# A change to a kernel

A Trainium2 kernel in raw Bass. Each change is traced through the code before it is run; then its result is given, and at the end why.

## The inputs

From the reference program:

~~~python
kernel_name = 'mk_sandwich_d1_jaxref_r4_856e08'
~~~

The reference program's inputs, by name, type and shape:

~~~text
L0_attn_hidden_states: float32 [4, 1024, 512]
L0_attn_W_in: float32 [512, 2048]
L0_attn_b_in: float32 [2048]
L0_attn_conv_w: float32 [4, 1024]
L0_attn_conv_b: float32 [1024]
L0_attn_W_x: float32 [1024, 160]
L0_attn_W_dt: float32 [128, 1024]
L0_attn_b_dt: float32 [1024]
L0_attn_W_out: float32 [1024, 512]
L0_attn_b_out: float32 [512]
L0_attn_a_log: float32 [1024, 16]
L0_attn_d_param: float32 [1024]
L0_ffn_SU_ug: float32 [512]
L0_ffn_SU_dp: float32 [2048]
L0_ffn_Wscale_ug: float32 [4096]
L0_ffn_Wscale_dp: float32 [512]
L0_ffn_W_up: float32 [2048, 512]
L0_ffn_W_gate: float32 [2048, 512]
L0_ffn_W_down: float32 [512, 2048]
~~~

## The kernel

This version passes the check below. Parts that the changes do not touch are left out, as marked.

~~~python
import concourse.bass as bass
from concourse import mybir
from contextlib import ExitStack
F32 = mybir.dt.float32
F32R = mybir.dt.float32r
ALU = mybir.AluOpType
ACT = mybir.ActivationFunctionType
P = 128
DM, DI, NST, DTR, KC = 512, 1024, 16, 128, 4
FF = 2048
BATCH, SEQ = 4, 1024
TOK = BATCH * SEQ
EPS = 1e-5
BIG = 3.0e38
T = 256
TB = T // P
NCH = TOK // T
CPB = SEQ // T
KT = DM // P
DT = DI // P
HALO = KC - 1
def wait_first(eng, sem, value, passed):
    eng.wait_ge(sem, value)
    eng.sem_inc(passed, 1)
def mamba_block(nc, x, W, scratch_bc, x2):
    ctx = ExitStack()
    with ctx:
        def sb(name, shape, dt=F32):
            return ctx.enter_context(nc.sbuf_tensor(name, shape, dt))
        def pb(name, shape):
            return ctx.enter_context(nc.psum_tensor(name, shape, F32))
        def sem(name):
            return ctx.enter_context(nc.semaphore(name))
        w_in = sb("w_in", [P, KT, 2 * DI])
        w_x = sb("w_x", [P, DT, DTR + 2 * NST])
        w_dt = sb("w_dt", [P, DI])
# ... lines 37 to 39 left out
        ident = sb("ident", [P, P])
# ... lines 41 to 46 left out
        a_neg = sb("a_neg", [P, DT, NST])
        lim = sb("lim", [P, NCH + 1, 2])
        lim_now = sb("lim_now", [P, 2])
# ... lines 50 to 60 left out
        xnT = [sb(f"xnT{i}", [P, KT, T]) for i in range(2)]
        hid = sb("hid", [P, DT, HALO + T])
        soft_e = hid[:, :, 0:T]
        soft_w = sb("soft_w", [P, DT, T])
        conv = [sb(f"conv{i}", [P, DT, T]) for i in range(2)]
        delta = [sb(f"delta{i}", [P, DT, T]) for i in range(2)]
        gate = sb("gate", [P, DT, T])
        u = sb("u", [P, DT, T])
        dtin = soft_w[:, 0, :]
        bc = soft_w[0:TB * 2 * NST, 1, 0:P]
        bcT = [sb(f"bcT{i}", [P, P // (2 * NST), 2 * NST]) for i in range(2)]
        NBG = 2
        NG = NST // NBG
# ... lines 74 to 91 stand in the diff
        bb_in = [sem("bb_in0"), sem("bb_in1")]
        e_done = sem("e_done"); w_done = sem("w_done"); q_done = sem("q_done"); ln_done = sem("ln_done")
        lq_done = sem("lq_done"); delta_done = sem("delta_done"); u_done = sem("u_done")
        da_done = sem("da_done"); da0_raw = sem("da0_raw"); da0_done = sem("da0_done"); inject_done = sem("inject_done"); prod_done = sem("prod_done"); dbx_done = sem("dbx_done"); half_done = sem("half_done"); scan_done = sem("scan_done")
        carry_done = sem("carry_done"); h_turned = sem("h_turned"); acc_done = sem("acc_done")
        y_turned = sem("y_turned"); y_skip = sem("y_skip"); y_gated = sem("y_gated"); out_mm = sem("out_mm")
        st2_done = sem("st2_done"); mv2_done = sem("mv2_done"); veps2_done = sem("veps2_done")
        rstd2_done = sem("rstd2_done"); shift2_done = sem("shift2_done"); res_done = sem("res_done")
        z_done = sem("z_done")
        NLOAD, NLATE = 8, 6
        sp_passed, pe_passed, dve_passed, pool_passed = (sem(f"{e}_passed") for e in ("sp", "pe", "dve", "pool"))
        FRONT_UNITS = ["xT"] * KT + ["hid"] * DT + ["conv"] * DT + ["dtin", "bcT"] + ["bc"] * TB + ["dt"] * DT
        U_FRONT, U_ALL = len(FRONT_UNITS), len(FRONT_UNITS) + DT
        assert U_FRONT % 4 == 0 and U_ALL % 4 == 0
        O_XT, O_HID, O_CONV = 0, KT, KT + DT
        O_DTIN = O_CONV + DT
        O_BCT = O_DTIN + 1
# ... lines 109 to 111 left out
        def unit(c, i):
            if isinstance(c, int) and c < 0:
                return i
            return c * U_ALL + (U_FRONT + i)
        def gate_unit(c, i, has_front):
            return unit(c, i + (O_GATE if has_front else 0))
# ... lines 118 to 131 left out
        def schedule(iteration, front0, epilogue):
# ... lines 133 to 137 left out
            return pair, lambda: (iteration(NCH - 1, (NCH - 1) % 2, True, False), epilogue())
        def run(eng, iteration, front0, epilogue):
            pair, finish = schedule(iteration, front0, epilogue)
            with eng.Fori(0, (NCH - 2) // 2) as p:
# ... lines 142 to 144 left out
        def _(sp):
            sp.dma_start(xb[:, :, :], x[0, :, :].rearrange("(a p) m -> p a m", p=P)).then_inc(x_in, 16)
            w_in_dram = W["W_in"].rearrange("(k p) n -> p k n", p=P)
            for dst, src in ((ident[:, :], W["ident"]), (taps[:, :, :], W["conv_w"]), (b_in[:, :], W["b_in"]),
                             (b_conv[:, :], W["conv_b"]), (b_dt[:, :], W["b_dt"]), (d_skip[:, :], W["d_param"]),
                             (a_neg[:, :, :], W["a_log"]), (w_in[:, :, 0:DI], w_in_dram[:, :, 0:DI])):
                sp.dma_start(dst, src).then_inc(loaded, 16)
            for dst, src in ((w_x[:, :, :], W["W_x"].rearrange("(k p) n -> p k n", p=P)), (w_dt[:, :], W["W_dt"]),
                             (w_in[:, :, DI:], w_in_dram[:, :, DI:]),
# ... lines 154 to 156 left out
            def b_rows(c, g):
                sp.dma_start(bb[g % 2][:, :, :],
                             scratch_bc[bass.ds(c, 1), NBG * g:NBG * (g + 1), :].broadcast_to([P, NBG, T])
                             ).then_inc(bb_in[g % 2], 16)
            def store_bc(c1):
                wait_first(sp, m_evac, unit(c1 - 1, O_BC + TB - 1) + 1, sp_passed)
                for tb in range(TB):
                    sp.dma_start(scratch_bc[bass.ds(c1, 1), :, tb * P:(tb + 1) * P].rearrange("a n t -> (a n) t"),
                                 bc[2 * NST * tb:2 * NST * (tb + 1), :]).then_inc(bc_stored, 16)
            def first_rows(c1, g, first):
                if g == 0:
                    wait_first(sp, bc_stored, 16 * TB * (c1 + 1), sp_passed)
                if not first:
                    wait_first(sp, dbx_done, (c1 - 1) * NST + NST - NBG + NBG * g, sp_passed)
# ... lines 171 to 175 left out
            def iteration(c, par, has_back, has_front):
                if has_front:
                    if isinstance(c, int) and c == 0:
                        wait_first(sp, m_filled, KT, sp_passed)
                    elif not isinstance(c, int):
                        wait_first(sp, m_filled, unit(c - 1, O_XT + KT - 1) + 1, sp_passed)
                    sp.dma_start(xb[:, :, :], x[bass.ds(c + 1, 1), :, :].rearrange("q (a p) m -> p (q a) m", p=P)).then_inc(x_in, 16)
                def more_rows(groups):
                    for g in groups:
                        wait_first(sp, dbx_done, c * NST + NBG * (g - 1), sp_passed)
                        b_rows(c, g)
                more_rows(range(2, 4))
                if has_back:
                    if has_front:
                        wait_first(sp, m_filled, unit(c, O_XT + KT - 1) + 1, sp_passed)
                    sp.dma_start(xb[:, :, :], x[bass.ds(c - 1, 1), :, :].rearrange("q (a p) m -> p (q a) m", p=P)).then_inc(res_in, 16)
                more_rows(range(4, NG - 1))
                if has_front:
                    store_bc(c + 1)
                more_rows([NG - 1])
                if has_front:
                    first_rows(c + 1, 0, False)
                    first_rows(c + 1, 1, False)
                if has_back:
                    wait_first(sp, z_done, TB * c, sp_passed)
                    sp.dma_start(x2[bass.ds(c - 1, 1), :, :].rearrange("q (a p) m -> p (q a) m", p=P), xb[:, :, :]).then_inc(x2_stored, 16)
                    wait_first(sp, x2_stored, 16 * c, sp_passed)
            def epilogue():
                sp.dma_start(xb[:, :, :], x[NCH - 1, :, :].rearrange("(a p) m -> p a m", p=P)).then_inc(res_in, 16)
                wait_first(sp, z_done, TB * NCH, sp_passed)
                sp.dma_start(x2[NCH - 1, :, :].rearrange("(a p) m -> p a m", p=P), xb[:, :, :]).then_inc(x2_stored, 16)
                wait_first(sp, x2_stored, 16 * NCH, sp_passed)
            run(sp, iteration, front0, epilogue)
        @block.tensor
        def _(pe):
            def take(i, number):
                if i % 2 == 0 and not (isinstance(number, int) and number < 4):
# ... lines 213 to 215 left out
            def xT(c, kt, par):
# ... lines 217 to 220 left out
                for tb in range(TB):
                    mm = pe.transpose(pM[:, slot_of(O_XT + kt), tb * P:(tb + 1) * P],
                                      xb[:, tb, kt * P:(kt + 1) * P], ident[:, :])
                mm.then_inc(m_filled, 1)
            def in_proj(c, i, column, src):
                take(i, unit(c, i))
                for kt in range(KT):
                    mm = pe.matmul(pM[:, slot_of(i), :], w_in[:, kt, column:column + P], src[:, kt, :],
                                   start=(kt == 0), stop=(kt == KT - 1))
                mm.then_inc(m_filled, 1)
# ... lines 231 to 234 left out
            def conv_taps(c, dt):
# ... lines 236 to 238 left out
                for k in range(KC):
                    mm = pe.matmul(pM[:, slot_of(O_CONV + dt), :], diag[:, dt * KC + k, :], hid[:, dt, k:k + T],
                                   start=(k == 0), stop=(k == KC - 1))
                mm.then_inc(m_filled, 1)
            def x_proj(c, par):
                pe.wait_ge(conv_done, c + 2)
                take(O_DTIN, unit(c, O_DTIN))
                for dt in range(DT):
                    mm = pe.matmul(pM[:, slot_of(O_DTIN), :], w_x[:, dt, 0:DTR], conv[1 - par][:, dt, :],
                                   start=(dt == 0), stop=(dt == DT - 1))
                mm.then_inc(m_filled, 1)
            def bc_proj(c, par):
                for tb in range(TB):
                    for dt in range(DT):
                        mm = pe.matmul(pM[:, slot_of(O_BCT), tb * 2 * NST:(tb + 1) * 2 * NST],
                                       conv[1 - par][:, dt, tb * P:(tb + 1) * P], w_x[:, dt, DTR:],
                                       start=(dt == 0), stop=(dt == DT - 1))
                mm.then_inc(m_filled, 1)
            def turn_bc(c, par):
                pe.wait_ge(m_evac, unit(c, O_BCT) + 1)
                for tb in range(TB):
                    take(O_BC + tb, unit(c, O_BC + tb))
                    pe.transpose(pM[:, slot_of(O_BC + tb), 0:P], bcT[1 - par][:, :, :].rearrange("p a n -> p (a n)"),
                                 ident[:, :]).then_inc(m_filled, 1)
            def dt_proj(c, par):
                for dt in range(DT):
                    take(O_DT + dt, unit(c, O_DT + dt))
                    pe.matmul(pM[:, slot_of(O_DT + dt), :], w_dt[:, dt * P:(dt + 1) * P], dtin[:, :],
                              start=True, stop=True).then_inc(m_filled, 1)
            def gates(c, dt, par, has_front):
                n = gate_unit(c, dt, has_front)
                take(dt, n)
                for kt in range(KT):
# ... lines 272 to 287 stand in the diff
                    if j >= 2:
                        pe.wait_ge(y_skip, (c - 1) * DT + 2 * (j - 1))
                    for a in range(2):
                        for tb in range(TB):
                            mm = pe.transpose(pX[:, j % 2, a * T + tb * P:a * T + (tb + 1) * P],
                                              acc[:, tb, (2 * j + a) * P:(2 * j + a + 1) * P], ident[:, :])
                    mm.then_inc(y_turned, 1)
            def out_proj(c, steps):
                for i in steps:
                    tb, dt = divmod(i, DT + 1)
                    if i == 0:
                        pe.wait_ge(y_gated, c)
                    if dt < DT:
                        pe.matmul(pX[:, tb, :], gate[:, dt, tb * P:(tb + 1) * P], w_out[:, dt, :], start=(dt == 0), stop=False)
                    else:
# ... lines 303 to 315 stand in the diff
                        if n == 2:
                            for kt in range(KT):
                                xT(c, kt, par)
                        for dt in PE_HID.get(n, ()):
# ... lines 320 to 325 stand in the diff
                            x_proj(c, par)
                        if n == 10:
                            bc_proj(c, par)
                        if n == 11:
                            turn_bc(c, par)
                            dt_proj(c, par)
                    if has_back and n in PE_OUT and not (n == 9 and has_front):
                        out_proj(c, PE_OUT[n])
                    for dt in PE_GATES.get(n, ()):
                        gates(c, dt, par, has_front)
            def front0():
# ... lines 337 to 340 left out
                    hidden(-1, dt, 1)
                pe.wait_ge(setup_d, DT * KC)
                for dt in range(DT):
                    conv_taps(-1, dt)
                pe.wait_ge(loaded_late, 16 * NLATE)
                x_proj(-1, 1)
                bc_proj(-1, 1)
# ... lines 348 to 354 stand in the diff
                out_proj(NCH, range(TB * (DT + 1)))
            run(pe, iteration, front0, epilogue)
        @block.scalar
        def _(act):
            def full(i, number):
                act.wait_ge(m_filled, number + (2 if i % 2 == 0 else 1))
            def xT(c, par):
# ... lines 362 to 364 left out
            def hidden(c, dt, par):
                if dt == 0:
                    act.wait_ge(halo_done, c + 2)
# ... lines 368 to 370 left out
            def conv_out(c, dt, par):
                if dt == 0 and not (isinstance(c, int) and c < 1):
# ... lines 373 to 379 left out
            def x_proj(c, par):
                full(O_DTIN, unit(c, O_DTIN))
                if not (isinstance(c, int) and c < 0):
                    act.wait_ge(delta_done, c + 1)
                act.activation(dtin[:, :], pM[:, O_DTIN % 4, :], ACT.Copy).then_inc(m_evac, 1)
                full(O_BCT, unit(c, O_BCT))
                act.activation(bcT[1 - par][:, 0:TB, :],
                               pM[:, O_BCT % 4, 0:TB * 2 * NST].rearrange("p (a n) -> p a n", a=TB), ACT.Copy).then_inc(m_evac, 1)
            def turn_bc(c):
                for tb in range(TB):
                    rows = slice(tb * 2 * NST, (tb + 1) * 2 * NST)
                    full(O_BC + tb, unit(c, O_BC + tb))
                    act.activation(bc[rows, :], pM[rows, (O_BC + tb) % 4, 0:P], ACT.Copy).then_inc(m_evac, 1)
            def dt_proj(c, par):
                for dt in range(DT):
                    full(O_DT + dt, unit(c, O_DT + dt))
                    act.activation(delta[1 - par][:, dt, :], pM[:, (O_DT + dt) % 4, :], ACT.Identity,
                                   bias=b_dt[:, dt:dt + 1]).then_inc(m_evac, 1)
            def soft_abs(c, par):
                act.wait_ge(m_evac, unit(c, O_DT + DT - 1) + 1)
                act.activation(soft_e, delta[1 - par][:, :, :], ACT.Abs).then_inc(e_done, 1)
            def soft_exp(c):
                act.wait_ge(e_done, 2 * (c + 1) + 1)
                act.activation(soft_e, soft_e, ACT.Exp, scale=-1.0).then_inc(e_done, 1)
            def soft_ln(c):
                act.wait_ge(q_done, c + 2)
                act.activation(soft_w[:, :, :], soft_w[:, :, :], ACT.Ln).then_inc(ln_done, 1)
# ... lines 407 to 420 stand in the diff
                full(dt, gate_unit(c, dt, has_front))
                act.activation(gate[:, dt, :], pM[:, dt % 4, :], ACT.Identity,
                               bias=b_in[:, DT + dt:DT + dt + 1]).then_inc(m_evac, 1)
            def late_gates(c, has_front, which):
                for dt in which:
                    gates(c, dt, has_front)
                if which and which[-1] == DT - 1:
                    act.wait_ge(m_evac, gate_unit(c, DT - 1, has_front) + 1)
                    act.activation(gate[:, :, :], gate[:, :, :], ACT.Silu).then_inc(gate_done, 1)
            def iteration(c, par, has_back, has_front):
# ... lines 431 to 437 stand in the diff
                        gates(c, dt, has_front)
                    if has_front:
                        for dt in ACT_HID_MID.get(n, ()):
                            hidden(c, dt, par)
                        for dt in ACT_CONV_MID.get(n, ()):
# ... lines 443 to 449 stand in the diff
                        gates(c, dt, has_front)
                    if has_front:
                        if n == 3:
                            xT(c, par)
                        for dt in ACT_HID_END.get(n, ()):
                            hidden(c, dt, par)
                        for dt in ACT_CONV_END.get(n, ()):
# ... lines 457 to 469 left out
            def front0():
                act.wait_ge(loaded, 16 * NLOAD)
                act.activation(a_neg[:, :, :], a_neg[:, :, :], ACT.Exp).then_inc(setup_a, 1)
# ... lines 473 to 486 left out
            def epilogue():
                late_gates(NCH - 1, False, range(DT))
            run(act, iteration, front0, epilogue)
        @block.vector
        def _(dve):
# ... lines 492 to 494 left out
                    dve.bn_stats(stats[:, tb, :], xb[:, tb, :]).then_inc(stats_done, 1)
                for tb in range(TB):
                    wait_first(dve, stats_done, TB * (c + 1) + tb + 1, dve_passed)
                    dve.bn_aggr(mv[:, tb, :], stats[:, tb, :]).then_inc(mv_done, 1)
            def norm(c):
                dve.wait_ge(rstd_done, c + 2)
                for tb in range(TB):
# ... lines 502 to 510 stand in the diff
                dve.tensor_scalar(hid[:, :, 0:HALO], hid[:, :, T:T + HALO], lim_now[:, 0:1], lim_now[:, 1:2],
                                  ALU.max, ALU.min).then_inc(halo_done, 1)
            def soft_q(c):
                dve.wait_ge(w_done, c + 2)
                dve.scalar_tensor_tensor(soft_e, soft_w[:, :, :], -1.0, soft_e, ALU.add, ALU.subtract).then_inc(q_done, 1)
            def soft_end(c, par):
                dve.wait_ge(ln_done, c + 2)
                dve.tensor_tensor(soft_w[:, :, :], soft_w[:, :, :], soft_e, ALU.subtract).then_inc(lq_done, 1)
# ... lines 519 to 557 stand in the diff
                    for a in range(2):
                        dt = 2 * j + a
                        dve.scalar_tensor_tensor(conv[1 - par][:, dt, :], conv[1 - par][:, dt, :], d_skip[:, dt:dt + 1],
                                                 pX[:, j % 2, a * T:(a + 1) * T], ALU.mult, ALU.add).then_inc(y_skip, 1)
            def out_stats(c, tb):
                dve.wait_ge(out_mm, TB * (c - 1) + tb + 1)
                dve.bn_stats(stats2[:, tb, :], pX[:, tb, :]).then_inc(st2_done, 1)
                wait_first(dve, st2_done, TB * (c - 1) + tb + 1, dve_passed)
                dve.bn_aggr(mv2[:, tb, :], stats2[:, tb, :]).then_inc(mv2_done, 1)
            def out_norm(c):
                dve.wait_ge(rstd2_done, c)
                dve.wait_ge(res_in, 16 * c)
                for tb in range(TB):
                    dve.scalar_tensor_tensor(shift2[:, tb:tb + 1], mv2[:, tb, 0:1], -1.0, rstd2[:, tb:tb + 1],
                                             ALU.mult, ALU.mult).then_inc(shift2_done, 1)
                for tb in range(TB):
                    dve.wait_ge(shift2_done, TB * (c - 1) + tb + 1)
                    dve.tensor_scalar(xb[:, tb, :], xb[:, tb, :], shift2[:, tb:tb + 1], None, ALU.add).then_inc(res_done, 1)
                for tb in range(TB):
                    dve.wait_ge(res_done, TB * (c - 1) + tb + 1)
                    dve.scalar_tensor_tensor(xb[:, tb, :], pX[:, tb, :], rstd2[:, tb:tb + 1], xb[:, tb, :],
                                             ALU.mult, ALU.add).then_inc(z_done, 1)
            def iteration(c, par, has_back, has_front):
# ... lines 581 to 599 stand in the diff
                        out_norm(c)
                    if has_front and n == 12:
                        soft_q(c)
# ... lines 603 to 609 stand in the diff
                dve.wait_ge(loaded, 16 * NLOAD)
                for dt in range(DT):
                    for k in range(KC):
                        dve.tensor_scalar(diag[:, dt * KC + k, :], ident[:, :], taps[:, dt, k:k + 1], None,
                                          ALU.mult).then_inc(setup_d, 1)
                dve.wait_ge(setup_a, 1)
                dve.tensor_scalar(a_neg[:, :, :], a_neg[:, :, :], -1.0, None, ALU.mult).then_inc(setup_d, 1)
# ... lines 617 to 623 stand in the diff
                out_norm(NCH)
            run(dve, iteration, front0, epilogue)
        @block.gpsimd
        def _(pool):
            def rsqrt(c, which):
                m, ve, r, sm, sv, sr = ((mv, veps, rstd, mv_done, veps_done, rstd_done),
                                        (mv2, veps2, rstd2, mv2_done, veps2_done, rstd2_done))[which]
                wait_first(pool, sm, TB * (c + 1), pool_passed)
                pool.tensor_scalar(ve[:, :], m[:, :, 1], EPS, 1.0, ALU.add, ALU.mult).then_inc(sv, 1)
                pool.wait_ge(sv, c + 1)
                pool.tensor_tensor(r[:, :], ve[:, :], half[:, :], ALU.pow).then_inc(sr, 1)
            def make_u(c, par, i):
                tiles = slice(i * DT // 2, (i + 1) * DT // 2)
                if i == 0:
                    pool.wait_ge(delta_done, c + 2)
# ... lines 639 to 644 stand in the diff
                rows = bb[g % 2][:, n % NBG:n % NBG + 1, :].broadcast_to([P, tiles.stop - tiles.start, T])
                pool.tensor_tensor(dbx[n % 2][:, tiles, :], u[:, tiles, :], rows, ALU.mult).then_inc(done if first else prod_done, 1)
                if first:
                    return
                if save_count is not None:
                    pool.wait_ge(carry_done, save_count)
                    pool.tensor_tensor(da0[:, n, :], da0[:, n, :], carry[:, n, :], ALU.mult).then_inc(inject_done, 1)
                    pool.wait_ge(inject_done, save_count)
                pool.wait_ge(prod_done, count)
                pool.tensor_tensor(dbx[n % 2][:, tiles, 0], dbx[n % 2][:, tiles, 0], da0[:, n, tiles], ALU.add).then_inc(done, 1)
            def first_product(c, par, i):
# ... lines 656 to 662 stand in the diff
                    pool.wait_ge(da0_done, c + 1)
                product(c, 0, slice(i * DT // 2, (i + 1) * DT // 2), (half_done, dbx_done)[i],
                        (c - 1) * (NST + 1) + i + 1, (c - 1) * NST + 1 if i == 0 else None)
            def b_times_u(c, n, par):
# ... lines 667 to 674 stand in the diff
                if not (isinstance(c, int) and c == -1):
                    pool.wait_ge(dbx_done, NST * (c + 1))
                if isinstance(c, int) and c == -1:
                    pool.wait_ge(setup_d, DT * KC + 1)
                pool.tensor_tensor(da0[:, :, :], a_neg[:, :, :].rearrange("p d n -> p n d"),
                                   delta[1 - par][:, :, 0:1].rearrange("p d a -> p a d").broadcast_to([P, NST, DT]),
                                   ALU.mult).then_inc(da0_raw, 1)
            def one_plus_e(c):
                pool.wait_ge(e_done, 2 * (c + 2))
                wait_first(pool, bc_stored, 16 * TB * (c + 2), pool_passed)
                pool.tensor_scalar(soft_w[:, :, :], soft_e, 1.0, 1.0, ALU.add, ALU.mult).then_inc(w_done, 1)
            def gating(c, par):
                pool.wait_ge(y_skip, DT * c)
                pool.wait_ge(gate_done, c)
                pool.tensor_tensor(gate[:, :, :], conv[1 - par][:, :, :], gate[:, :, :], ALU.mult).then_inc(y_gated, 1)
            def iteration(c, par, has_back, has_front):
                first_product(c, par, 1)
# ... lines 692 to 697 stand in the diff
                        gating(c, par)
                    if has_front and n == 13:
                        one_plus_e(c)
                if has_front:
                    decay0(c, par)
                    first_product(c + 1, 1 - par, 0)
                if has_back:
# ... lines 705 to 719 stand in the diff
                first_product(0, 0, 0)
            def epilogue():
                gating(NCH, NCH % 2)
                rsqrt(NCH - 1, 1)
            run(pool, iteration, front0, epilogue)
HT = FF // P
T2 = 512
# ... lines 727 to 731 left out
def hadamard_block(nc, W, scratch_w):
    ctx = ExitStack()
    with ctx:
        def sb(name, shape, dt=F32):
            return ctx.enter_context(nc.sbuf_tensor(name, shape, dt))
        def sem(name):
            return ctx.enter_context(nc.semaphore(name))
# ... lines 739 to 764 left out
        before = [sum(len(s) for _, s in JOBS[:j]) for j in range(len(JOBS) + 1)]
# ... lines 766 to 793 left out
        def butterflies(eng, j, s, mine):
# ... lines 795 to 804 left out
            if mine == "plus":
                eng.tensor_tensor(d0, s0, s1, ALU.add)
# ... lines 807 to 810 left out
        def _(dve):
            dve.wait_ge(small_in, 64)
            dve.tensor_scalar(su_ug[:, :], su_ug[:, :], float(DM) ** -0.5, None, ALU.mult).then_inc(su_done, 1)
            dve.tensor_scalar(su_dp[:, :], su_dp[:, :], float(FF) ** -0.5, None, ALU.mult).then_inc(su_done, 1)
# ... lines 815 to 817 left out
            for t in range(TILES):
# ... lines 819 to 821 left out
                dve.scalar_tensor_tensor(scaled[i // GROUP % NS][:, t % GROUP, :], ps[i % 4][:, :], su_dp[:, t:t + 1],
                                         wscale[:, :], ALU.mult, ALU.mult).then_inc(down_evac, 1)
# ... lines 824 to 840 left out
        def _(act):
            act.wait_ge(su_done, 2)
            for i in range(2 * TILES):
# ... lines 844 to 846 left out
                act.activation(scaled[i // GROUP % NS][:, t % GROUP, :], ps[i % 4][:, :], ACT.Copy,
                               scale=su_ug[:, t // 4:t // 4 + 1]).then_inc(evac, 1)
def ffn_block(nc, x2, W, scratch_w, scratch_part, out):
    ctx = ExitStack()
    with ctx:
        def sb(name, shape, dt=F32):
            return ctx.enter_context(nc.sbuf_tensor(name, shape, dt))
        def pb(name):
            return ctx.enter_context(nc.psum_tensor(name, [P, T2], F32))
        def sem(name):
            return ctx.enter_context(nc.semaphore(name))
# ... lines 858 to 867 left out
        ident = sb("ident2", [P, P])
# ... lines 869 to 872 left out
        pT = [pb(f"pT{i}") for i in range(2)]
        pg = [pb(f"pg{i}") for i in range(2)]
        pu = [pb(f"pu{i}") for i in range(2)]
        po = [pb(f"po{i}") for i in range(2)]
# ... lines 877 to 886 left out
        sp_passed, dve_passed, pool_passed = (sem(f"f_{e}_passed") for e in ("sp", "dve", "pool"))
# ... lines 888 to 910 left out
        def ck_is(ck, value):
            return isinstance(ck, int) and ck == value
# ... lines 913 to 921 left out
        def _(sp):
            sp.dma_start(ident[:, :], W["ident"]).then_inc(small_in, 16)
            sp.dma_start(scale_ug[:, :], W["Wscale_ug"]).then_inc(small_in, 16)
            def load_xs(chunk, step_no):
                if not (isinstance(step_no, int) and step_no == 0):
                    wait_first(sp, xT_filled, KT * step_no, sp_passed)
                sp.dma_start(xs[:, :, :], x2[bass.ds(chunk, 1), :, :].rearrange("c (a p) m -> p (c a) m", p=P)).then_inc(xs_in, 16)
            def step(half_no, ck, base, more):
# ... lines 930 to 934 left out
                rows = lambda t: t[bass.ds(ck, 1), :, :].rearrange("c (a p) m -> p (c a) m", p=P)
# ... lines 936 to 938 left out
                else:
                    if not (isinstance(ck, int) and ck == 0):
# ... lines 941 to 949 left out
        def _(pool):
# ... lines 951 to 959 left out
            def rsqrt(count, m, ve, r, m_sem, v_sem, r_sem):
                wait_first(pool, m_sem, TB2 * count, pool_passed)
                pool.tensor_scalar(ve[:, :, 0], m[:, :, 1], EPS, 1.0, ALU.add, ALU.mult).then_inc(v_sem, 1)
# ... lines 963 to 966 left out
            def first(step_no):
# ... lines 968 to 983 left out
            run(pool, first, step)
        @block.tensor
        def _(pe):
            pe.wait_ge(small_in, 32)
            def turn_x(step_no, tiles):
                pe.wait_ge(xn_done, TB2 * (step_no + 1))
                for kt in tiles:
                    if kt >= 2:
                        pe.wait_ge(x_lo, KT * step_no + kt - 1)
                    for tb in range(TB2):
                        mm = pe.transpose(pT[kt % 2][:, tb * P:(tb + 1) * P], xs[:, tb, kt * P:(kt + 1) * P], ident[:, :])
                    mm.then_inc(xT_filled, 1)
            PASSES = ((0, 0), (0, 1), (1, 0))
            def step(half_no, ck, base, more):
                i = ck + base
                pe.wait_ge(x_lo, KT * (i + 1))
                for ft in range(FT):
                    for bank, which, freed, filled in ((pg, 1, silu_done, gate_mm), (pu, 0, p_done, up_mm)):
# ... lines 1002 to 1005 left out
                        elif ck_is(ck, 0) and ft == 0:
                            pe.wait_ge(w_lo, half_no * PIECES + UG)
                        for kt in range(KT):
                            for n, (a, b) in enumerate(PASSES):
                                lo = which * FH + ft * P
                                mm = pe.matmul(bank[ft % 2][:, :], wug[a][:, kt, lo:lo + P], xT[b][:, kt, :],
                                               start=(kt == 0 and n == 0), stop=(kt == KT - 1 and n == len(PASSES) - 1))
                        mm.then_inc(filled, 1)
# ... lines 1014 to 1017 left out
                for tb in range(TB2):
                    if more and tb == 1:
                        turn_x(i + 1, range(2, KT))
                    if tb == 0 and not (isinstance(i, int) and i == 0):
                        pe.wait_ge(o_evac, TB2 * i)
                    elif tb >= 2:
                        pe.wait_ge(o_evac, TB2 * i + tb - 1)
                    for ft in range(FT):
                        if tb == 0:
                            pe.wait_ge(p_lo, FT * i + ft + 1)
                        for n, (a, b) in enumerate(PASSES):
                            mm = pe.matmul(po[tb % 2][:, :], prod[a][:, ft, tb * P:(tb + 1) * P], wd[b][:, ft, :],
                                           start=(ft == 0 and n == 0), stop=(ft == FT - 1 and n == len(PASSES) - 1))
                    mm.then_inc(down_mm, 1)
            run(pe, lambda step_no: turn_x(step_no, range(KT)), step)
        @block.scalar
        def _(act):
# ... lines 1035 to 1048 left out
            def step(half_no, ck, base, more):
                i = ck + base
                for ft in range(FT):
# ... lines 1052 to 1056 left out
                    act.activation(s_gate[ft % 2][:, :], pg[ft % 2][:, :], ACT.Silu,
                                   scale=scale_ug[:, HT + f:HT + f + 1]).then_inc(silu_done, 1)
                    act.wait_ge(p_done, FT * i + ft + 1)
                    if ft == 0 and not (isinstance(i, int) and i == 0):
# ... lines 1061 to 1065 left out
                if half_no == 0:
                    for tb in range(TB2):
                        act.wait_ge(down_mm, TB2 * i + tb + 1)
                        if tb == 0 and not (isinstance(i, int) and i == 0):
# ... lines 1070 to 1073 left out
        def _(dve):
# ... lines 1075 to 1087 left out
            def norm(step_no):
                dve.wait_ge(rstd_done, step_no + 1)
                for tb in range(TB2):
                    dve.tensor_scalar(xs[:, tb, :], xs[:, tb, :], mv[:, tb, 0:1], rstd[:, tb, :],
                                      ALU.subtract, ALU.mult).then_inc(xn_done, 1)
# ... lines 1093 to 1101 left out
            def step(half_no, ck, base, more):
                i = ck + base
                for ft in range(FT):
# ... lines 1105 to 1110 left out
                    dve.scalar_tensor_tensor(p[ft % 2][:, :], pu[ft % 2][:, :], scale_ug[:, f:f + 1], s_gate[ft % 2][:, :],
                                             ALU.mult, ALU.mult).then_inc(p_done, 1)
# ... lines 1113 to 1122 left out
                if half_no:
                    for tb in range(TB2):
# ... lines 1125 to 1127 left out
                        dve.tensor_tensor(part[:, tb, :], po[tb % 2][:, :], part[:, tb, :], ALU.add).then_inc(o_evac, 1)
# ... lines 1129 to 1134 left out
                    for tb in range(TB2):
                        dve.tensor_scalar(part[:, tb, :], part[:, tb, :], omv[:, tb, 0:1], orstd[:, tb, :],
                                          ALU.subtract, ALU.mult).then_inc(o_normed, 1)
                    for tb in range(TB2):
                        dve.wait_ge(o_normed, TB2 * ck + tb + 1)
                        dve.tensor_tensor(res[:, tb, :], res[:, tb, :], part[:, tb, :], ALU.add).then_inc(o_done, 1)
# ... lines 1141 to 1145 left out
def kernel(**inputs):
# ... lines 1147 to 1156 left out
    for name in _INS:
# ... lines 1158 to 1161 left out
        elif short == "a_log":
            a = a.reshape(DT, P, NST).transpose(1, 0, 2)
        elif short in ("W_up", "W_gate", "W_down"):
            a = a.T
        elif short in by_partition:
            a = a.reshape(-1, P).T
        give(short, a)
    give("ident", np.eye(P, dtype=np.float32))
# ... lines 1170 to 1175 left out
    scratch_bc = nc.dram_tensor("scratch_bc", (NCH, 2 * NST, T), F32, kind="Internal").ap()
    x = W["hidden_states"].rearrange("b l m -> (b l) m").rearrange("(c t) m -> c t m", t=T)
# ... lines 1178 to 1182 left out
    mamba_block(nc, x, W, scratch_bc, x2.rearrange("(c t) m -> c t m", t=T))
# ... lines 1184 to 1187 left out
~~~

## The check

Each version is built for the chip and then run in the instruction-level simulator with its race detector on. The run must end, and the outputs must be finite and agree with the reference within bounds. A version can fail by a data race, a semaphore race, a deadlock, NaN or inf, wrong values, a read of memory that it has not written, or a refusal by the build. The simulator fills memory that was never written with NaN and refuses most reads of bytes that still belong to an earlier tile.

## Change 1, to the kernel above

~~~diff
--- before.py
+++ after.py
@@ -74,18 +74,19 @@
         bb = [sb(f"bb{i}", [P, NBG, T]) for i in range(2)]
         dbx = [sb(f"dbx{i}", [P, DT, T]) for i in range(2)]
         h = [sb(f"h{i}", [P, DT, T]) for i in range(2)]
-        da = sb("da", [P, DT, T])
         carry = sb("carry", [P, NST, DT])
         da0 = sb("da0", [P, NST, DT])
         acc = sb("acc", [P, TB, DI])
-        hT = [pb(f"hT{i}", [P, DI]) for i in range(2)]
+        NQ, DQ = 4, DT // 4
+        hT = pb("hT", [P, DI])
+        da = [pb(f"decay{i}", [P, DQ, T]) for i in range(2)]
         pM = pb("pM", [P, 4, T])
         pX = pb("pX", [P, 2, DM])
         loaded = sem("loaded"); loaded_late = sem("loaded_late"); setup_d = sem("setup_d"); setup_p = sem("setup_p"); setup_a = sem("setup_a")
         x_in = sem("x_in"); res_in = sem("res_in"); x2_stored = sem("x2_stored")
         stats_done = sem("stats_done"); mv_done = sem("mv_done"); veps_done = sem("veps_done")
         rstd_done = sem("rstd_done"); xn_done = sem("xn_done")
-        halo_done = sem("halo_done"); lim_done = sem("lim_done")
+        da_zeroed = sem("da_zeroed"); halo_done = sem("halo_done"); lim_done = sem("lim_done")
         m_filled = sem("m_filled"); m_evac = sem("m_evac")
         conv_done = sem("conv_done"); gate_done = sem("gate_done")
         bc_stored = sem("bc_stored")
@@ -272,16 +273,15 @@
                     mm = pe.matmul(pM[:, slot_of(dt), :], w_in[:, kt, DI + dt * P:DI + (dt + 1) * P], xnT[par][:, kt, :],
                                    start=(kt == 0), stop=(kt == KT - 1))
                 mm.then_inc(m_filled, 1)
-            def turn_h(c, n):
-                for tb in range(TB):
-                    i = TB * n + tb
-                    if tb == 0:
-                        pe.wait_ge(scan_done, c * (NST * 2) + 2 * (n + 1))
-                    if not (isinstance(c, int) and c == 0 and i < 2):
-                        pe.wait_ge(acc_done, c * (NST * TB) + i - 1)
-                    for dt in range(DT):
-                        mm = pe.transpose(hT[i % 2][:, dt * P:(dt + 1) * P], h[n % 2][:, dt, tb * P:(tb + 1) * P], ident[:, :])
-                    mm.then_inc(h_turned, 1)
+            def turn_h(c, n, tb):
+                i = TB * n + tb
+                if tb == 0:
+                    pe.wait_ge(scan_done, c * (NST * NQ) + NQ * (n + 1))
+                if not (isinstance(c, int) and c == 0 and i < 1):
+                    pe.wait_ge(acc_done, c * (NST * TB) + i)
+                for dt in range(DT):
+                    mm = pe.transpose(hT[:, dt * P:(dt + 1) * P], h[n % 2][:, dt, tb * P:(tb + 1) * P], ident[:, :])
+                mm.then_inc(h_turned, 1)
             def turn_y(c):
                 pe.wait_ge(acc_done, c * (NST * TB))
                 for j in range(DT // 2):
@@ -303,13 +303,13 @@
                         pe.matmul(pX[:, tb, :], ones[:, :], b_out[:, :], start=False, stop=True).then_inc(out_mm, 1)
             def iteration(c, par, has_back, has_front):
                 for n in range(NST):
+                    if has_back and n == 1:
+                        turn_y(c)
                     if n:
-                        turn_h(c, n - 1)
+                        turn_h(c, n - 1, 0)
                     elif has_back:
-                        turn_h(c - 1, NST - 1)
+                        turn_h(c - 1, NST - 1, 0)
                     if has_back:
-                        if n == 1:
-                            turn_y(c)
                         for dt in PE_GATES_LATE.get(n, ()):
                             gates(c - 1, dt, 1 - par, True)
                     if has_front:
@@ -320,6 +320,11 @@
                             hidden(c, dt, par)
                         for dt in PE_CONV.get(n, ()):
                             conv_taps(c, dt)
+                    if n:
+                        turn_h(c, n - 1, 1)
+                    elif has_back:
+                        turn_h(c - 1, NST - 1, 1)
+                    if has_front:
                         if n == 9:
                             if has_back:
                                 out_proj(c, PE_OUT[n])
@@ -348,7 +353,8 @@
                 turn_bc(-1, 1)
                 dt_proj(-1, 1)
             def epilogue():
-                turn_h(NCH - 1, NST - 1)
+                for tb in range(TB):
+                    turn_h(NCH - 1, NST - 1, tb)
                 for dt in sum(PE_GATES_LATE.values(), ()):
                     gates(NCH - 1, dt, (NCH - 1) % 2, False)
                 turn_y(NCH)
@@ -407,14 +413,18 @@
             def first_decay(c):
                 act.wait_ge(da0_raw, c + 2)
                 act.activation(da0[:, :, :], da0[:, :, :], ACT.Exp).then_inc(da0_done, 1)
-            def exps(c, n, par, hf):
-                if n == 0 and hf == 0:
-                    act.wait_ge(delta_done, c + 1)
-                if not (isinstance(c, int) and c == 0 and n == 0):
-                    act.wait_ge(scan_done, c * (NST * 2) + 2 * n + hf - 1)
-                for dt in range(hf * DT // 2, (hf + 1) * DT // 2):
-                    e = act.activation(da[:, dt, 1:], delta[par][:, dt, 1:], ACT.Exp, scale=a_neg[:, dt, n:n + 1])
-                e.then_inc(da_done, 1)
+            def exps(c, n, par, quarters):
+                for q in quarters:
+                    if n == 0 and q == 0:
+                        act.wait_ge(delta_done, c + 1)
+                    if isinstance(c, int) and c == 0 and n == 0 and q < 2:
+                        act.wait_ge(da_zeroed, 2)
+                    else:
+                        act.wait_ge(scan_done, c * (NST * NQ) + NQ * n + q - 1)
+                    for j in range(DQ):
+                        dt = DQ * q + j
+                        e = act.activation(da[q % 2][:, j, 1:], delta[par][:, dt, 1:], ACT.Exp, scale=a_neg[:, dt, n:n + 1])
+                    e.then_inc(da_done, 1)
             def gates(c, dt, has_front):
                 if dt == 0 and not (isinstance(c, int) and c == 0):
                     act.wait_ge(out_mm, TB * c)
@@ -431,7 +441,7 @@
                 for n in range(NST):
                     if n == 0 and not (isinstance(c, int) and c == 0):
                         first_decay(c - 1)
-                    exps(c, n, par, 0)
+                    exps(c, n, par, (0, 1))
                     if has_back:
                         late_gates(c - 1, True, ACT_GATES_LATE_MID.get(n, ()))
                     for dt in ACT_GATES_MID.get(n, ()):
@@ -443,7 +453,7 @@
                             conv_out(c, dt, par)
                         if n == 12:
                             turn_bc(c)
-                    exps(c, n, par, 1)
+                    exps(c, n, par, (2, 3))
                     if has_back:
                         late_gates(c - 1, True, ACT_GATES_LATE_END.get(n, ()))
                     for dt in ACT_GATES_END.get(n, ()):
@@ -502,9 +512,6 @@
                     dve.tensor_scalar(xb[:, tb, :], xb[:, tb, :], mv[:, tb, 0:1], rstd[:, tb:tb + 1],
                                       ALU.subtract, ALU.mult).then_inc(xn_done, 1)
             def halo(c):
-                if not (isinstance(c, int) and c < 1):
-                    dve.wait_ge(carry_done, c * NST)
-                dve.tensor_copy(lim_now[:, :], lim[:, bass.ds(c + 1, 1), :].rearrange("p a b -> p (a b)")).then_inc(lim_done, 1)
                 dve.wait_ge(lim_done, c + 2)
                 if not (isinstance(c, int) and c < 0):
                     dve.wait_ge(m_evac, unit(c - 1, O_DT + DT - 1) + 1)
@@ -519,39 +526,33 @@
                 dve.wait_ge(lq_done, c + 2)
                 dve.scalar_tensor_tensor(delta[1 - par][:, :, :], delta[1 - par][:, :, :], 0.0, soft_w[:, :, :],
                                          ALU.max, ALU.add).then_inc(delta_done, 1)
-            def scans(c, n):
-                if n:
-                    dve.wait_ge(dbx_done, c * NST + n + 1)
-                if not (isinstance(c, int) and c == 0 and n < 2):
-                    dve.wait_ge(h_turned, c * (NST * TB) + TB * (n - 1))
-                    dve.wait_ge(carry_done, c * NST + n - 1)
-                for hf in range(2):
-                    tiles = slice(hf * DT // 2, (hf + 1) * DT // 2)
-                    row = lambda t: t[:, tiles, :].rearrange("p d t -> p (d t)")
-                    dve.wait_ge(da_done, c * (NST * 2) + 2 * n + hf + 1)
-                    if n == 0:
-                        dve.wait_ge(*((half_done, c + 1) if hf == 0 else (dbx_done, c * NST + 1)))
-                    dve.tensor_tensor_scan(row(h[n % 2]), row(da), row(dbx[n % 2]), 0.0,
+            def scan_pair(c, n, first):
+                if first == 0:
+                    if n:
+                        dve.wait_ge(dbx_done, c * NST + n + 1)
+                    if not (isinstance(c, int) and c == 0 and n < 2):
+                        dve.wait_ge(h_turned, c * (NST * TB) + TB * (n - 1))
+                        dve.wait_ge(carry_done, c * NST + n - 1)
+                if n == 0:
+                    dve.wait_ge(*((half_done, c + 1) if first == 0 else (dbx_done, c * NST + 1)))
+                for q in range(first, first + 2):
+                    tiles = slice(q * DQ, (q + 1) * DQ)
+                    row = lambda t: t.rearrange("p d t -> p (d t)")
+                    dve.wait_ge(da_done, c * (NST * NQ) + NQ * n + q + 1)
+                    dve.tensor_tensor_scan(row(h[n % 2][:, tiles, :]), row(da[q % 2][:, :, :]), row(dbx[n % 2][:, tiles, :]), 0.0,
                                            ALU.mult, ALU.add).then_inc(scan_done, 1)
-            def save(c, n):
-                dve.wait_ge(scan_done, c * (NST * 2) + 2 * (n + 1))
-                if not (isinstance(c, int) and c == 0):
-                    dve.wait_ge(dbx_done, c * NST + n + 1)
-                dve.tensor_scalar(carry[:, n, :], h[n % 2][:, :, T - 1], lim_now[:, 1:2], lim_now[:, 0:1],
-                                  ALU.min, ALU.max).then_inc(carry_done, 1)
-            def add_h(c, n, par):
-                for tb in range(TB):
-                    i = TB * n + tb
-                    cn = bcT[par][:, tb, NST + n:NST + n + 1]
-                    dve.wait_ge(h_turned, c * (NST * TB) + i + 1)
-                    if n == 0:
-                        if not (isinstance(c, int) and c == 0):
-                            dve.wait_ge(y_turned, (DT // 2) * c)
-                        dve.tensor_scalar(acc[:, tb, :], hT[i % 2][:, :], cn, None, ALU.mult).then_inc(acc_done, 1)
-                    else:
-                        dve.wait_ge(acc_done, c * (NST * TB) + i - TB + 1)
-                        dve.scalar_tensor_tensor(acc[:, tb, :], hT[i % 2][:, :], cn, acc[:, tb, :],
-                                                 ALU.mult, ALU.add).then_inc(acc_done, 1)
+            def add_h(c, n, par, tb):
+                i = TB * n + tb
+                cn = bcT[par][:, tb, NST + n:NST + n + 1]
+                dve.wait_ge(h_turned, c * (NST * TB) + i + 1)
+                if n == 0:
+                    if not (isinstance(c, int) and c == 0):
+                        dve.wait_ge(y_turned, (DT // 2) * c)
+                    dve.tensor_scalar(acc[:, tb, :], hT[:, :], cn, None, ALU.mult).then_inc(acc_done, 1)
+                else:
+                    dve.wait_ge(acc_done, c * (NST * TB) + i - TB + 1)
+                    dve.scalar_tensor_tensor(acc[:, tb, :], hT[:, :], cn, acc[:, tb, :],
+                                             ALU.mult, ALU.add).then_inc(acc_done, 1)
             def skip(c, par):
                 for j in range(DT // 2):
                     dve.wait_ge(y_turned, (DT // 2) * (c - 1) + j + 1)
@@ -581,19 +582,22 @@
                 for n in range(NST):
                     if n == 1 and has_front:
                         norm_stats(c)
-                    if has_back and n == 0:
-                        add_h(c - 1, NST - 1, 1 - par)
-                        save(c - 1, NST - 1)
-                    if n == 0 and has_front:
+                    if n == 2 and has_front:
                         halo(c)
-                    scans(c, n)
+                    scan_pair(c, n, 0)
                     if n == 2 and has_front:
                         norm(c)
                     if has_back and n == 1:
                         skip(c, par)
                     if n:
-                        add_h(c, n - 1, par)
-                        save(c, n - 1)
+                        add_h(c, n - 1, par, 0)
+                    elif has_back:
+                        add_h(c - 1, NST - 1, 1 - par, 0)
+                    scan_pair(c, n, 2)
+                    if n:
+                        add_h(c, n - 1, par, 1)
+                    elif has_back:
+                        add_h(c - 1, NST - 1, 1 - par, 1)
                     if has_back and n in (13, 14):
                         out_stats(c, n - 13)
                     if has_back and n == 15:
@@ -603,7 +607,9 @@
                     if has_front and n == 13:
                         soft_end(c, par)
             def front0():
-                dve.wait_ge(setup_p, 7 + NCH // CPB + 1)
+                dve.wait_ge(setup_p, 6 + NCH // CPB + 1)
+                for t in da:
+                    dve.memset(t[:, :, 0:1], 0.0).then_inc(da_zeroed, 1)
                 norm_stats(-1)
                 halo(-1)
                 norm(-1)
@@ -617,7 +623,8 @@
                 soft_q(-1)
                 soft_end(-1, 1)
             def epilogue():
-                add_h(NCH - 1, NST - 1, (NCH - 1) % 2)
+                for tb in range(TB):
+                    add_h(NCH - 1, NST - 1, (NCH - 1) % 2, tb)
                 skip(NCH, NCH % 2)
                 for tb in range(TB):
                     out_stats(NCH, tb)
@@ -639,6 +646,18 @@
                     if not (isinstance(c, int) and c < 0):
                         pool.wait_ge(dbx_done, NST * (c + 1))
                 pool.tensor_tensor(u[:, tiles, :], delta[par][:, tiles, :], conv[par][:, tiles, :], ALU.mult).then_inc(u_done, 1)
+            def set_lim(c):
+                if not (isinstance(c, int) and c < 0):
+                    wait_first(pool, carry_done, c * NST, pool_passed)
+                pool.tensor_copy(lim_now[:, :], lim[:, bass.ds(c + 1, 1), :].rearrange("p a b -> p (a b)")).then_inc(lim_done, 1)
+            def save(c, n):
+                if n == 0:
+                    pool.wait_ge(lim_done, c + 2)
+                if not (isinstance(c, int) and c == 0):
+                    pool.wait_ge(dbx_done, c * NST + n + 1)
+                wait_first(pool, scan_done, c * (NST * NQ) + NQ * (n + 1), pool_passed)
+                pool.tensor_scalar(carry[:, n, :], h[n % 2][:, :, T - 1], lim_now[:, 1:2], lim_now[:, 0:1],
+                                   ALU.min, ALU.max).then_inc(carry_done, 1)
             def product(c, n, tiles, done, count, save_count):
                 g = n // NBG
                 first = isinstance(c, int) and c == 0
@@ -656,7 +675,7 @@
                 if i == 0:
                     pool.wait_ge(bb_in[0], 16 * ((NG // 2) * c + 1))
                     if not (isinstance(c, int) and c == 0):
-                        pool.wait_ge(scan_done, (c - 1) * (NST * 2) + 2 * (NST - 1))
+                        save(c - 1, NST - 2)
                 make_u(c - 1, par, i)
                 pool.wait_ge(u_done, 2 * c + i + 1)
                 if i == 0 and not (isinstance(c, int) and c == 0):
@@ -667,8 +686,10 @@
                 g = n // NBG
                 if n % NBG == 0:
                     pool.wait_ge(bb_in[g % 2], 16 * ((NG // 2) * c + g // 2 + 1))
-                if not (isinstance(c, int) and c == 0 and n < 2):
-                    pool.wait_ge(scan_done, c * (NST * 2) + 2 * (n - 1))
+                if n >= 2:
+                    save(c, n - 2)
+                elif not (isinstance(c, int) and c == 0):
+                    save(c - 1, NST - 1)
                 product(c, n, slice(0, DT), dbx_done, (c - 1) * (NST + 1) + n + 2, (c - 1) * NST + n + 1)
             def decay0(c, par):
                 pool.wait_ge(delta_done, c + 2)
@@ -692,6 +713,8 @@
                 for n in range(NST):
                     if n:
                         b_times_u(c, n, par)
+                    if n == 1:
+                        set_lim(c)
                     if n == 3 and has_front:
                         rsqrt(c + 1, 0)
                     if n == 4 and has_back:
@@ -705,15 +728,16 @@
                     rsqrt(c - 1, 1)
             def front0():
                 pool.memset(hid[:, :, :], 0.0).then_inc(setup_p, 1)
-                pool.memset(da[:, :, 0:1], 0.0).then_inc(setup_p, 1)
                 for t in bcT:
                     pool.memset(t[:, TB:, :], 0.0).then_inc(setup_p, 1)
                 pool.memset(half[:, :], -0.5).then_inc(setup_p, 1)
                 pool.memset(lim[:, :, 0:1], -BIG).then_inc(setup_p, 1)
                 pool.memset(lim[:, :, 1:2], BIG).then_inc(setup_p, 1)
-                pool.wait_ge(setup_p, 7)
+                pool.wait_ge(setup_p, 6)
                 for c in range(0, NCH + 1, CPB):
                     pool.memset(lim[:, c, :], 0.0).then_inc(setup_p, 1)
+                pool.wait_ge(setup_p, 6 + NCH // CPB + 1)
+                set_lim(-1)
                 rsqrt(0, 0)
                 one_plus_e(-1)
                 decay0(-1, 1)
~~~

### Trace

1. Hunks in order.
 - Buffers: SBUF `da` goes. `hT` becomes one `[P, DI]` PSUM tensor, and `da` becomes two PSUM tensors `[P, DQ, T]` with `NQ, DQ = 4, 2`. Semaphore `da_zeroed` is new.
 - PE `turn_h` takes `tb`, with new `scan_done` and `acc_done` targets. `turn_y` moves ahead of it at n=1. The tb=1 call follows `hidden`/`conv_taps`. The epilogue loops over tb.
 - ACT `exps` runs by quarters, two at each old place.
 - DVE: `halo` loses its `lim_now` copy and moves from n=0 to n=2. `scans` becomes `scan_pair`, `save` leaves, and `add_h` is split by tb and interleaved. DVE zeroes column 0 of `da`.
 - Pool gains `set_lim` and `save`. Calls of `save` replace its direct `scan_done` waits. The setup count drops from 7 to 6.

2. PSUM space. `hT` is 1024×4 = 4096 B, or 2 banks. Each `da` is 2×256×4 = 2048 B, one bank, so two. `pM` is 4096 B and `pX` is 4096 B, two banks each. The total is 8 of 8, as before (4+2+2). Every size is a multiple of 2 KiB, so no bank is shared between tensors. SBUF shrinks.

3. Operand legality. The scan reads `da` from PSUM and `dbx` from SBUF, writing SBUF. The Trainium skill (PSUM page) allows a VectorE instruction one PSUM tensor input, which this obeys. ACT writes fp32 to PSUM and the DVE memset is fp32. Pool touches `h`, `carry`, `lim` and `lim_now`, all SBUF. `hT` is never touched by Pool. The two pointer scalars of `save` share fp32.

4. Can ACT write a `da` bank while DVE reads it? ACT quarter q waits `scan_done >= 64c + 4n + q - 1`. For c=0,n=0,q=2 that is 1: quarter 0 done, bank 0 free. For q=3 it is 2. For n=1,q=0 it is 3: quarter 2 of n=0 done. For c=1,n=0,q=0 it is 63, the bank-0 scan of n=15. The scan then waits `da_done >= 64c+4n+q+1`. The bank ping-pong is exact, so no collision arises there.

5. Who writes column 0? `dve.memset(t[:, :, 0:1], 0.0)` runs twice, and ACT quarters 0 and 1 wait `da_zeroed >= 2`. Scans follow through `da_done`. `exps` writes only `1:`, so the zero survives, and each channel restarts inside the flattened 512-element scan.

6. Single `hT`. `turn_h(c,n,tb)` with i=2n+tb waits `acc_done >= 32c+i`, i.e. every earlier `add_h` complete. `add_h` waits `h_turned >= 32c+i+1`. At c=0,i=0 no wait is needed; at i=1 the target is 1. PE and DVE alternate strictly on both banks. `add_h` with n>0 still waits for `acc_done` of i-2.

7. `h` reuse. `scan_pair(c,n,0)` waits `h_turned >= 32c+2(n-1)`, covering `turn_h(n-2,1)`, and `carry_done >= 16c+n-1`, covering `save(n-2)`. For c≥1,n=0 the targets are 32c-2 and 16c-1. The latter is met by `save(c-1,14)` in `first_product(c,..,0)`. For n=1 it is 16c, met by `save(c-1,15)` in `b_times_u(c,1)`, ahead of the product DVE also needs.

8. `dbx` reuse lost its direct wait. Before writing `dbx[n % 2]`, Pool now runs `save(c,n-2)`, which waits `scan_done >= 64c+4(n-1)`, all four quarters of n-2. For n=1 it is 64c; for n=0 it is 64(c-1)+60. The protection is equivalent.

9. `carry`. `save(c,n)` overwrites column n after `dbx_done >= 16c+n+1`, so product n has injected the old one. `product` waits `carry_done` at its old counts: for (c,1), 16(c-1)+2, long met. Saves are issued in order 0..15, so counts name the right columns. The last chunk ends after `save(13)`; scan 15 needs 16·15+14, which is exactly that.

10. `lim_now`. `set_lim(-1)` makes `lim_done` 1 and `set_lim(c)` makes it c+2. `save(c,0)` at Pool n=2 waits c+2 and comes after `set_lim(c)` at n=1. `set_lim(c)` waits 16c saves, so the older readers on Pool are done. Could `halo(c-1)` still be reading? `hidden(c-1,0)` on ACT waits its `halo_done`, and `delta_done`, which Pool waits in `decay0(c-1)`, follows from ACT work after that. Ordered. At c=15 the index is 16 of 17 rows.

11. `halo(c)` at DVE n=2 needs `set_lim(c)`. Pool reaches that after product 1, which DVE already consumed at n=1. `hidden(c,0)` waits for halo; xT is filled at n=2, so no earlier use is needed.

12. Setup count: `hid` 1, `bcT` 2, `half` 1, `lim` 2 = 6; then c=0,4,8,12,16 gives 5. DVE waits 6+16//4+1 = 11. It matches. Unseen `setup_p` waits, if any, cannot be checked.

13. Does a cycle form at n=0 or n=1? PE `turn_h(c-1,15,1)` needs `add_h(c-1,15,0)`, which DVE runs after `scan_pair(c,0,0)`. That scan needs only 32c-2 turns. At n=1, `turn_y(c)` needs `acc_done` 32c, from DVE n=0. Its j≥2 parts need `skip`, which stands before `add_h(c,0,..,0)`. `add_h` waits `y_turned` 4c, given by that `turn_y`. No cycle.

14. At n=2, `norm` waits `rstd_done`, from Pool n=3. Pool there needs `save(c,1)`, i.e. scans of n=1 complete, and they are. PE `xT` follows `norm` and precedes `turn_h(c,1,1)`. ACT evacuates xT at the end of n=3, after quarters 2 and 3, which need `scan_pair(3,0)` and thus `turn_h(1,1)` of PE n=2. No loop, provided the late gates have freed the slots.

15. Slack is smaller now. `add_h(n-1,..,0)` stands before `scan_pair(n,2)`, so ACT `exps(n+1)` needs PE to have finished iteration n-1. At n=11 PE issues `turn_bc` and `dt_proj` after `turn_h(10,1)`. ACT `turn_bc` is in the middle of n=12, before quarters 2 and 3, which need `scan_pair(12,0)` and `h_turned` 32c+22, already given. If ACT `dt_proj` and `soft_exp` are at the end of n=12, PE finishes and `soft_q` (DVE, end of n=12) is met. Those call lines are left out.

16. `out_stats(c,0)` after n=13 waits `out_mm`; `out_proj` for tb 0 must be issued by PE n=13, and tb 1 by n=14, because the next `turn_h(..,1)` needs a later `add_h`. `PE_OUT` is left out, so this cannot be closed on values. Nothing printed breaks it.

17. End of chunk. `out_norm` waits `rstd2_done`, behind Pool `first_product(c+1,..,0)`. That needs `save(c,14)` (scans of 14 done) and `da0_done` from ACT's next n=0, which precedes `exps`. ACT's n=15 quarters need only `scan_pair(15,0)`. Reachable. Epilogue: two `turn_h` against two `add_h` alternate cleanly.

18. Weighing. Banks, counts, buffer reuse and first writes close. The riskiest new access is ACT's write of PSUM `da[q % 2]` beside DVE's scan, closed by `act.wait_ge(scan_done, c * (NST * NQ) + NQ * n + q - 1)`. The remaining doubt is a deadlock through the unseen schedule tables. The printed lines show none, so a pass is forecast.

Verdict before the run: it passes the check (chance of passing: 79 in 100).

### Result

The version passed the check. It also gave the right result on a Trainium2 chip.

## Why change 1 passed

A near version deadlocked:

~~~text
DeadlockException: Deadlock detected!
simulate(): machine quiescent with 41 timeline(s) still parked — deadlock:
  core 0 I-1354: parked on SemWait { wait: SyncWait { sync_type: semaphore, id: 153, ant_name: Some("acc_done"), wait_mode: sem_ge_reg, wait_value: None, wait_reg: Some("PE_tmp_1351") }, receive_overhead_ns: 29 }
  core 0 I-3494: park
~~~

From that version to this one (the hunks that bear on the fault; 2 others are left out):

~~~diff
--- before.py
+++ after.py
@@ -274,14 +274,13 @@
                                    start=(kt == 0), stop=(kt == KT - 1))
                 mm.then_inc(m_filled, 1)
-            def turn_h(c, n):
-                for tb in range(TB):
-                    i = TB * n + tb
-                    if tb == 0:
-                        pe.wait_ge(scan_done, c * (NST * NQ) + NQ * (n + 1))
-                    if not (isinstance(c, int) and c == 0 and i < 1):
-                        pe.wait_ge(acc_done, c * (NST * TB) + i)
-                    for dt in range(DT):
-                        mm = pe.transpose(hT[:, dt * P:(dt + 1) * P], h[n % 2][:, dt, tb * P:(tb + 1) * P], ident[:, :])
-                    mm.then_inc(h_turned, 1)
+            def turn_h(c, n, tb):
+                i = TB * n + tb
+                if tb == 0:
+                    pe.wait_ge(scan_done, c * (NST * NQ) + NQ * (n + 1))
+                if not (isinstance(c, int) and c == 0 and i < 1):
+                    pe.wait_ge(acc_done, c * (NST * TB) + i)
+                for dt in range(DT):
+                    mm = pe.transpose(hT[:, dt * P:(dt + 1) * P], h[n % 2][:, dt, tb * P:(tb + 1) * P], ident[:, :])
+                mm.then_inc(h_turned, 1)
             def turn_y(c):
                 pe.wait_ge(acc_done, c * (NST * TB))
@@ -305,11 +304,11 @@
             def iteration(c, par, has_back, has_front):
                 for n in range(NST):
+                    if has_back and n == 1:
+                        turn_y(c)
                     if n:
-                        turn_h(c, n - 1)
+                        turn_h(c, n - 1, 0)
                     elif has_back:
-                        turn_h(c - 1, NST - 1)
+                        turn_h(c - 1, NST - 1, 0)
                     if has_back:
-                        if n == 1:
-                            turn_y(c)
                         for dt in PE_GATES_LATE.get(n, ()):
                             gates(c - 1, dt, 1 - par, True)
@@ -322,4 +321,9 @@
                         for dt in PE_CONV.get(n, ()):
                             conv_taps(c, dt)
+                    if n:
+                        turn_h(c, n - 1, 1)
+                    elif has_back:
+                        turn_h(c - 1, NST - 1, 1)
+                    if has_front:
                         if n == 9:
                             if has_back:
~~~

The order at `n == 1` could most easily have broken. `hT` is one tensor, so `turn_h(c, 0, 1)` waits for `acc_done` at 32c+1, which `add_h(c, 0, par, 0)` gives. DVE issues that only after `skip(c, par)`, and `skip` waits for `y_turned`, which only `turn_y(c)` raises. `add_h` at n=0 itself waits `dve.wait_ge(y_turned, (DT // 2) * c)`. So PE must issue `turn_y(c)` before its wait at 32c+1. The lines `if has_back and n == 1:` and `turn_y(c)`, ahead of `turn_h(c, n - 1, 0)`, ensure this. Of `acc_done`, `turn_y` needs only 32c, which DVE gives in its n=0.

The near version called `turn_h(c, n - 1)` with both tb before `turn_y(c)`. Its second tb parks PE on `acc_done`, DVE is stuck in `skip`, and `turn_y` is never reached. I-1354, parked on `acc_done` through a `PE_tmp` register, fits a c held in a register; that the other parked timelines include DVE in `skip` is likely, since the message is cut. With two `hT` tensors the older targets, `i - 1`, asked for no more than 32c at this place, so the order was harmless. The rule comes from the code: an in-order engine must not wait on an increment whose producer needs a later instruction of that same engine. Moving only `turn_y`, or only the tb=1 call, was not run.

The trace in hindsight. The forecast was right. Step 13 decided it: it found that `skip` stands before `add_h(c,0,..,0)` and that `turn_y` gives `add_h` its `y_turned`, though it did not say that `skip` also waits for `turn_y`, nor that PE's new order is what opens the loop. Step 18 named the `da` banks as the riskiest access; the near run points to PE order instead. Recounted, 8 PSUM banks, `da_zeroed` 2, targets 63, 32c-2, 16c-1, 254 and `setup_p` 11 all hold. Steps 14, 15 and 16 leaned on left-out lines (slot release, ACT's late calls, `PE_OUT`); the pass settles that these do not block in the simulator, and the chip gave the right result.

To carry over. When two ping-pong buffers become one, recount each wait on the consumer and check, at every place where the two engines also exchange another result that the consumer needs before it gives the awaited increment (here `y_turned`), that the producer issues that result before the new, stricter wait.
